# A change to a kernel

A Trainium2 kernel in raw Bass. Each change is traced through the code before it is run; then its result is given, and at the end why.

## The inputs

The reference program's inputs, by name, type and shape:

~~~text
x: float32 [12500, 32]
src: int32 [412500]
dst: int32 [412500]
edge_type_86: int32 [412500]
L0_gnn_attn_w: float32 [64]
L1_gnn_weight: float32 [16, 32, 32]
L1_gnn_w_comp: float32 [86, 16]
L1_gnn_self_loop_weight: float32 [32, 32]
L1_gnn_A1_w: float32 [32, 32]
L1_gnn_A1_b: float32 [32]
L1_gnn_A2_w: float32 [32, 32]
L1_gnn_A2_b: float32 [32]
L1_gnn_rel_emb: float32 [86, 32]
~~~

## The kernel

This version passes the check below. Parts that the changes do not touch are left out, as marked.

~~~python
from contextlib import ExitStack
import concourse.bass as bass
from concourse import mybir
fp32 = mybir.dt.float32
bf16 = mybir.dt.bfloat16
u32 = mybir.dt.uint32
ALU = mybir.AluOpType
ACT = mybir.ActivationFunctionType
AX = mybir.AxisListType
P = 128
N, D, E = 12500, 32, 412500
RELS, BASES = 86, 16
J = 98
NP = P * J
K = 62
GROUPS = 52
T = K * GROUPS
EP = P * T
EB = 512
NEB = EP // EB
SB = 14
SH = SB // 2
# ... lines 23 to 25 left out
KT = T - GROUPS1 * K1
NB = 4
QUADS = GROUPS // NB
F0 = D + 2
W0 = D + 2
R8 = 16
RP = -(-RELS // R8)
SLOTS = RP * R8
# ... lines 34 to 36 left out
STORED = (RP - 1) * W1 + M1 + (RELS - (RP - 1) * R8) * D
CN = 3 * D + SLOTS
CHUNKS = 7
TB = 3
JQ = J // CHUNKS
WC = RELS * D + CN
PB = 512 // D
BIG = 1.0e38
FAR = 4.0e6
SLOPE = 0.01
EPS = 1e-5
assert 2 * (GROUPS - NB + 1) == J and PB == R8 and GROUPS1 % 2 == 0 and 0 < KT < K1
assert E <= EP and T * (P - 1) < E and N <= NP and EP % EB == 0 and J % SB == 0
class Order:
    def __init__(self, engine, sem):
        self.engine, self.sem, self.count = engine, sem, 0
    def done(self, ins):
        ins.then_inc(self.sem, 1)
        self.count += 1
        self.engine.wait_ge(self.sem, self.count)
def build(nc, x, src, dst, etype, attn_w, weight, w_comp, self_w, a1_w, a1_b, a2_w, a2_b, rel_emb, out):
    def dram(name, shape, dt=fp32):
        return nc.dram_tensor(name, shape, dt, kind="Internal").ap()
# ... lines 60 to 65 left out
    feat0_d = dram("layer0_rows", (NP, F0))
# ... lines 67 to 73 left out
    with ExitStack() as ctx:
        def sb(name, shape, dt=fp32):
            return ctx.enter_context(nc.sbuf_tensor(name, shape, dt))
        def sem(name):
            return ctx.enter_context(nc.semaphore(name))
        cont = sb("same_dst_as_before", [P, T])
# ... lines 80 to 90 left out
        identb = sb("identity_b", [P, P], bf16)
# ... lines 92 to 110 left out
        one = sb("chunk_scalars", [P, 16])
        first_u = sb("first_dst_index", [P, 1], u32)
        cedge_u = sb("first_segment_end_index", [P, 1], u32)
        cbase_u = sb("chunk_base_u", [P, 1], u32)
        prev, cnt, full, thr, cbase, cedge, y0init, mnew, mcar, e1, e2, cneg = (one[:, i:i + 1] for i in range(12))
        ylast = sb("last_y_hat", [P, D])
        rel_u = sb("slot_u", [P, R8], u32)
        slots = sb("slot", [P, R8])
        rel = sb("relation_of_edge", [P, 2, K1], u32)
        crow = sb("carry_row", [P, 2 * D])
        cin = sb("carry_in", [P, 3, D + 1])
        cfix = sb("carry_fixed", [P, 2 * D])
        cnb = sb("carry_back", [P, 2, D + 1])
        LOW = 25800
        AW = LOW + T
        arena = sb("arena", [P, AW])
        sdst_e = arena[:, LOW:AW]
        def view(at, shape, dt=None):
            n = 1
            for s in shape:
                n *= s
            assert at + n <= AW
            v = arena[:, at:at + n]
            if dt is not None:
                v = v.bitcast(dt)
                shape = shape[:-1] + [shape[-1] * (2 if dt == bf16 else 1)]
            if len(shape) == 2:
                v = v.rearrange("p (a b) -> p a b", b=shape[1])
            if len(shape) == 3:
                v = v.rearrange("p (a b c) -> p a b c", b=shape[1], c=shape[2])
            return v
        place_at = [0]
        def take(shape, dt=None):
            v = view(place_at[0], shape, dt)
            n = 1
            for size in shape:
                n *= size
            place_at[0] += n
            return v
# ... lines 150 to 158 left out
        place_at[0] = 0
        g0_from_top = view(LOW - NB * K * F0, [NB, K, F0])
        g0 = [g0_from_top[:, NB - 1 - b, :, :] for b in range(NB)]
        feat0 = agg[:, :, :].rearrange("p j c -> p (j c)")[:, 0:J * F0].rearrange("p (j c) -> p j c", c=F0)
        r0 = take([K, W0])
        r0t = take([D + 1, K + 1])
        x0x = take([D + 1, K + 1])
        e0 = take([K])
        el0 = take([K])
        neg0 = take([K])
        tm0 = take([K])
        d0 = take([2 * K])
        ct = take([3 * P])
        cy = take([P])
        cn = take([P])
        cd = take([2 * P])
        cf = take([P])
        tb = view(0, [TB, RP, W1])
        place_at[0] = TB * RP * W1
        hsp = take([J + 1, P], bf16)
        hT = take([TB, P], bf16)
        centered = zeros[:, 0:JQ * D].rearrange("p (j c) -> p j c", c=D)
        squares = zeros[:, JQ * D:2 * JQ * D].rearrange("p (j c) -> p j c", c=D)
        place_at[0] = 0
# ... lines 183 to 195 left out
        ps = ctx.enter_context(nc.psum_tensor("ps", [P, 8, 512], fp32))
        counted = ps[:, 6:8, :].rearrange("p b c -> p (b c)")[:, 0:NEB]
        nidp = ps[:, 7, 512 - J:512]
        by_column = ps[:, 0:7, :].rearrange("p b c -> p (b c)")
        hrow = by_column[:, 0:T].bitcast(u32)
        z0p = by_column[:, 0:T]
        rest = by_column[0:D + 1, 0:WC]
        b0t = ps[:, 0:5, :].rearrange("p b c -> p (b c)")[:, 0:(D + 1) * (K + 1)].rearrange(
            "p (c k) -> p c k", k=K + 1)
        x0b = ps[:, 5, 0:K]
        sdp = ps[:, 6, 0:K]
        neg0p, slope0 = (ps[:, 7, i * K:(i + 1) * K] for i in range(2))
        m0 = ps[:, 7, 2 * K:4 * K + 2].rearrange("p (a k) -> p a k", a=2)
        zp = ps[:, 0:2, :].rearrange("p b c -> p (b c)")[:, 0:D * (K1 + 1)].rearrange("p (c k) -> p c k", k=K1 + 1)
        msp = zp
        zp_tail = ps[:, 0:2, :].rearrange("p b c -> p (b c)")[:, 0:D * (KT + 1)].rearrange(
            "p (c k) -> p c k", k=KT + 1)
        relp = [ps[:, 4 + i, 0:K1] for i in range(2)]
        which = ps[:, 6, 0:K1 * R8].rearrange("p (k a) -> p k a", a=R8)
# ... lines 215 to 221 left out
        s_pool_init = sem("s_pool_init")
        s_set = sem("s_set")
        s_v = sem("s_v")
# ... lines 225 to 230 left out
        s_index_d = sem("s_index_d")
# ... lines 232 to 247 left out
        s_feat0_d = sem("s_feat0_d")
# ... lines 249 to 254 left out
        s_idx_first = sem("s_idx_first")
        s_idx0 = [sem(f"s_idx0_{i}") for i in range(NB)]
        s_g0 = [sem(f"s_g0_{i}") for i in range(NB)]
        s_g0_free = sem("s_g0_free")
        s_d0 = sem("s_d0")
        s_x0 = sem("s_x0")
        s_sde = sem("s_sde")
        s_sdp = sem("s_sdp")
        s_scan0 = sem("s_scan0")
        s_r0 = sem("s_r0")
        s_r0_d = [sem(f"s_r0_d{i}") for i in range(NB)]
        s_r0_free = sem("s_r0_free")
        s_cin = sem("s_cin")
# ... lines 268 to 277 left out
        s_src_d = sem("s_src_d")
# ... lines 279 to 283 left out
        s_identb = sem("s_identb")
        s_wrel = sem("s_wrel")
# ... lines 286 to 314 left out
        STEP = 2 * TB
        ready = [0] + list(range(TB + 1, J - 1, STEP)) + [J]
        PARTS = len(ready) - 1
# ... lines 318 to 320 left out
        AHEAD = 2 * JQ
        ZEROED = 16 * (GROUPS + J // 2)
        INDEX, START = 10, 10
# ... lines 324 to 327 left out
        def edges(ap, lo, hi):
            return ap[lo * T:hi * T].rearrange("(p t) -> p t", t=T)
        def nodes(ap, lo, hi):
            return ap[lo * J:hi * J, :].rearrange("(p j) c -> p j c", j=J)
        def flat(ap):
            return ap.rearrange("p c k -> p (c k)")
        def by_edge(ap):
            return ap[:, :, 1:].rearrange("p c k -> p k c")
        def spread(ap, shape):
            return ap.unsqueeze(len(ap.shape)).to_broadcast(shape)
        block = ctx.enter_context(nc.Block())
        @block.sync
        def _(sp):
# ... lines 341 to 348 left out
            def load_edges(tile, ap, landed):
                ap = ap.bitcast(u32)
                for lo, hi in cuts:
                    sp.dma_start(tile[lo:hi, :], edges(ap, lo, hi)).then_inc(landed, 16)
                sp.dma_start(tile[whole:P, 0:e_rest],
                             ap[whole * T:E].rearrange("(p t) -> p t", p=1)).then_inc(landed, 16)
# ... lines 355 to 360 left out
            src_c = src_d.rearrange("(p t) c -> p (t c)", t=T)
            sp.dma_start(src_c, srci).then_inc(s_src_d, 16)
            sp.wait_ge(s_sdst, 1)
            sp.dma_start(sdst_d.rearrange("(p j) c -> p (j c)", j=J), small[:, :]).then_inc(s_sdst_d, 16)
# ... lines 365 to 368 left out
            sp.dma_start(prev[1:P, :], dst_chunks[0:P - 1, T - 1:T],
                         allow_slow_non_contiguous=True).then_inc(s_prev, 16)
            sp.dma_start(last_d.rearrange("(k c) -> k c", c=1),
                         dst_d.rearrange("(k e) c -> k (e c)", e=EB)[:, EB - 1:EB],
                         allow_slow_non_contiguous=True).then_inc(s_last_d, 16)
            sp.wait_ge(s_last_d, 16)
            sp.dma_start(samples, last_d.partition_broadcast(P)).then_inc(s_samples, 16)
# ... lines 376 to 393 left out
            sp.wait_ge(s_row, 1)
            sp.dma_start(row_d.rearrange("(p t) c -> p (t c)", t=T), rowi).then_inc(s_index_d, 16)
            sp.dma_start(rel_d.rearrange("(p t) c -> p (t c)", t=T), par).then_inc(s_index_d, 16)
            sp.dma_start(end_d[0:1].rearrange("(a b) -> a b", a=1), zeros[0:1, 0:1]).then_inc(s_end_d, 16)
            sp.wait_ge(s_end, 1)
            sp.dma_start(end_d[1:1 + P].rearrange("(p j) -> p j", j=1), end[:, J - 1:J],
                         allow_slow_non_contiguous=True).then_inc(s_end_d, 16)
            sp.wait_ge(s_end_d, 32)
            sp.dma_start(start[:, 0:1], end_d[0:P].rearrange("(p j) -> p j", j=1),
                         allow_slow_non_contiguous=True).then_inc(s_start, 16)
            row_c = row_d.rearrange("(p t) c -> p (t c)", t=T)
            sp.wait_ge(s_z0_d, 16 * J)
            sp.dma_start(z0, z0_d.rearrange("(p t) c -> p (t c)", t=T)).then_inc(s_z0, 16)
            sp.wait_ge(s_wparts, 1)
            high, middle, low = wa, wb, wlow
            for i, part in enumerate((high, middle, low)):
                sp.dma_start(wbias[i:i + 1, :], part[D:D + 1, RELS * D:WC]).then_inc(s_wplaced, 16)
            sp.wait_ge(s_wplaced, 48)
            for to, parts in ((wa, (middle, low, high)), (wb, (low, high, middle))):
                for i, part in enumerate(parts):
                    sp.dma_start(to[(i + 1) * D:(i + 2) * D, :], part[0:D, :]).then_inc(s_wplaced, 16)
            sp.wait_ge(s_src_d, 16)
            z1_h = z1_d.rearrange("(p k t) c -> p k (t c)", p=P, t=K // 2)
            r0_c = r0_d.rearrange("(p t) c -> p t c", t=T)
            def store0(b, g, turn):
                sp.wait_ge(s_r0, g + 1)
                sp.dma_start(r0_c[:, bass.ds(g * K, K), :], r0).then_inc(s_r0_d[b], 16)
                sp.wait_ge(s_r0_d[b], 16 * turn)
                sp.sem_inc(s_r0_free, 1)
                sp.dma_start(z1_h[:, bass.ds(g * 2, 2), :], zeros[:, :].unsqueeze(1).to_broadcast([P, 2, K * D // 2])) \
                    .then_inc(s_zero1_d, 16)
            t_j = table_d.rearrange("(p j r) c -> p j (r c)", j=J, r=RP)
            def clear_unused(g):
                sp.dma_start(t_j[:, bass.ds(g * 2, 2), STORED:RP * W1],
                             zeros[:, 0:RP * W1 - STORED].unsqueeze(1).to_broadcast([P, 2, RP * W1 - STORED])) \
                    .then_inc(s_zero1_d, 16)
            for it in range(0, QUADS - 1):
                for b in range(NB):
                    store0(b, NB * it + b, it + 1)
                    clear_unused(NB * it + b)
                    sp.dma_start(idx[:, b, :], src_c[:, bass.ds((NB * it + b + NB) * K, K)]).then_inc(s_idx0[b], 16)
            for b in range(NB):
                store0(b, GROUPS - NB + b, QUADS)
                if b == 0:
                    clear_unused(GROUPS - NB)
            for b in range(2):
                sp.wait_ge(s_g0[b], 16 * K * QUADS)
                sp.dma_start(idx[:, b, 0:K1], row_c[:, b * K1:(b + 1) * K1]).then_inc(s_idx1[b], 16)
            def store_table(b, n):
                sp.wait_ge(s_ev_act, 6 * n + 12)
                sp.wait_ge(s_ev_dve, 3 * n + 6)
                sp.dma_start(t_j[:, bass.ds(n, 1), 0:STORED].rearrange("p a c -> p (a c)"),
                             tb[:, b, :, :].rearrange("p r c -> p (r c)")[:, 0:STORED]).then_inc(s_tb[b], 16)
# ... lines 447 to 461 left out
            def load1(at, k=K1):
                sp.dma_start(z1[:, 0:k, :], z1_c[:, bass.ds(at, k), :]).then_inc(s_z1, 16)
            def load_rel(b, at, k=K1):
                sp.dma_start(rel[:, b, 0:k], rel_c[:, bass.ds(at, k)]).then_inc(s_rel[b], 16)
            def store1(b, g, turn, k=K1):
                sp.wait_ge(s_r1, g + 1)
                sp.dma_start(r1_c[:, bass.ds(g * K1, k), :], r1[:, 0:k, :]).then_inc(s_r1_d[b], 16)
                sp.wait_ge(s_r1_d[b], 16 * turn)
                sp.sem_inc(s_r1_free, 1)
# ... lines 471 to 493 left out
            for q in range(J // JQ):
                sp.wait_ge(s_out, q + 1)
                at = slice(q * JQ, (q + 1) * JQ)
                for lo, hi in cuts:
                    sp.dma_start(nodes(out, lo, hi)[:, at, :], xt[lo:hi, at, :]).then_inc(s_out_d, 16)
                    stores += 1
                n = min(n_rest - q * JQ, JQ)
# ... lines 501 to 506 left out
            sp.wait_ge(s_zero1_d, ZEROED)
            sp.wait_ge(s_feat0_d, 16)
            sp.wait_ge(s_sdst_d, 16)
            sp.wait_ge(s_yhat_d, 16)
            sp.wait_ge(s_cfix_d, 32)
        @block.gpsimd
        def _(pool):
            def gather(tile, table, index, done):
                pool.indirect_dma_start(tile, None, table, bass.IndirectOffsetOnAxis(ap=index, axis=0)) \
                    .then_inc(done, 16)
            pool.iota(nid_u[:, :], [[1, J]], base=0, channel_multiplier=J).then_inc(s_pool_init, 1)
            pool.iota(cbase_u[:, :], [[0, 1]], base=0, channel_multiplier=T).then_inc(s_pool_init, 1)
            pool.iota(rel_u[:, :], [[1, R8]], base=0, channel_multiplier=0).then_inc(s_pool_init, 1)
            pool.memset(ident[:, :], 0.0).then_inc(s_pool_init, 1)
            pool.wait_ge(s_pool_init, 4)
            pool.affine_select(out=ident[:, :], in_=ident[:, :], compare_op=ALU.not_equal, fill=1.0,
                               base=0, pattern=[[-1, P]], channel_multiplier=1).then_inc(s_pool_init, 1)
            pool.wait_ge(s_feat0_d, 16)
            def first0(b, lo=0, hi=K):
                pool.wait_ge(s_idx_first, 1)
                for k in range(lo, hi):
                    gather(g0[b][:, k, :], feat0_d, idx[:, b, k:k + 1], s_g0[b])
            first0(0)
            first0(1)
            pool.wait_ge(s_index_d, 32)
            first0(2)
            first0(3, 0, INDEX)
# ... lines 534 to 543 left out
            def score_at_start(j):
                pool.indirect_dma_start(z0_d, bass.IndirectOffsetOnAxis(ap=scat[:, j:j + 1], axis=0),
                                        small[:, j:j + 1], None, bounds_check=EP - 1, oob_is_err=False) \
                    .then_inc(s_z0_d, 16)
# ... lines 548 to 553 left out
            first0(3, INDEX + START, K)
            for it in range(1, QUADS):
                for b in range(NB):
                    pool.wait_ge(s_idx0[b], 16 * it)
                    pool.wait_ge(s_g0_free, NB * it + b - 1)
                    pool.nop(nofuse=True)
                    for k in range(K):
                        gather(g0[b][:, k, :], feat0_d, idx[:, b, k:k + 1], s_g0[b])
            def fix(rows, width, all_stored, groups, turn):
                pool.wait_ge(all_stored, groups + 1)
                gather(crow[:, 0:width], rows, cedge_u[:, 0:1], s_crow)
                pool.wait_ge(s_cfix, turn)
                pool.indirect_dma_start(rows, bass.IndirectOffsetOnAxis(ap=cedge_u[:, 0:1], axis=0),
                                        cfix[:, 0:width], None).then_inc(s_cfix_d, 16)
                pool.wait_ge(s_cfix_d, 16 * turn)
            fix(r0_d, W0, s_r0_free, GROUPS, 1)
# ... lines 570 to 603 left out
        def _(act):
# ... lines 605 to 610 left out
            act.wait_ge(s_in, 8 * 16)
            act.activation(dstf, dsti, ACT.Copy).then_inc(s_dstf, 1)
            act.wait_ge(s_pool_init, 5)
            act.activation(identb[:, :], ident[:, :], ACT.Copy).then_inc(s_identb, 1)
            act.wait_ge(s_wps, 1)
            per = 5
            for q in range(0, D, per):
                n = min(per, D - q)
                act.activation(wall[0:D, 0:RELS * D].rearrange("i (r o) -> i o r", o=D)[:, q:q + n, :],
                               ps[0:D, q // per, 0:n * RELS].rearrange("i (o r) -> i o r", r=RELS),
                               ACT.Copy).then_inc(s_wrel, 1)
            act.activation(wall[:, RELS * D + 3 * D:RELS * D + 3 * D + RELS], ps[0:D + 1, 6, 2 * RELS:3 * RELS], ACT.Copy).then_inc(s_wrel, 1)
            act.wait_ge(s_wrel, 8)
            act.wait_ge(s_w, 160)
            act.activation(rest, wall[:, :], ACT.Copy).then_inc(s_wrel, 1)
            act.wait_ge(s_wparts, 1)
            act.wait_ge(s_z0, 16)
            act.activation(z0p, z0, ACT.Copy).then_inc(s_z0p, 1)
            act.wait_ge(s_sde, 1)
            act.activation(sdp, sdst_e[:, 0:K], ACT.Copy).then_inc(s_sdp, 1)
            def soft0(g, u, more):
                b = u % 2
                act.wait_ge(s_d0, g + 1)
                act.activation(x0b, d0[:, K:2 * K], ACT.Exp)
                act.activation(x0x[:, :, 1:K + 1], d0[:, 0:K].unsqueeze(1).to_broadcast([P, D + 1, K]), ACT.Exp) \
                    .then_inc(s_x0, 1)
                if more:
                    act.activation(sdp, sdst_e[:, bass.ds((g + 1) * K, K)], ACT.Copy).then_inc(s_sdp, 1)
                act.wait_ge(s_r0_free, g + 1)
                act.activation(r0[:, :, D + 1], m0[:, b, 1:K + 1], ACT.Copy)
                act.wait_ge(s_scan0, g + 1)
                act.activation(r0[:, :, 0:D + 1], by_edge(r0t), ACT.Copy).then_inc(s_r0, 1)
            for it in range(0, QUADS - 1):
                for u in range(NB):
                    soft0(NB * it + u, u, True)
            for u in range(NB):
                soft0(GROUPS - NB + u, u, u < NB - 1)
            act.wait_ge(s_cd, 1)
            act.activation(cd[0:D + 1, :], cd[0:D + 1, :], ACT.Exp).then_inc(s_cx, 1)
            act.wait_ge(s_ce, 1)
            act.activation(one[:, 9:11], one[:, 9:11], ACT.Exp).then_inc(s_cex, 1)
            def root(c):
                at = slice(ready[c], ready[c + 1])
                act.wait_ge(s_sqrt_in, 1 + c)
                act.activation(rstd[:, at], small[:, at], ACT.Sqrt).then_inc(s_sqrt, 1)
            root(0)
            act.sem_inc(s_ev_act, 6)
            def take_transposed(b):
                act.activation(hT[:, b, :], ps[:, 7, 0:2 * P], ACT.Copy).then_inc(s_hT, 1)
            act.wait_ge(s_tp, 1)
            take_transposed(0)
            def slot(n, b):
# ... lines 663 to 666 left out
                for q in (0, 2, 4):
                    act.wait_ge(s_pbank, 6 * n + q + 1)
                    act.activation(tb[:, b, q, M1:W1], ps[:, q, :], ACT.Copy).then_inc(s_ev_act, 1)
                act.wait_ge(s_pnode, n + 2)
                act.activation(tb[:, b, :, X1:M1], ps[:, 6, 0:2 * D].unsqueeze(1).to_broadcast([P, RP, 2 * D]),
                               ACT.Copy).then_inc(s_ev_act, 1)
                act.activation(tb[:, b, :, 0:X1], ps[:, 6, 3 * D:CN].rearrange("p (r a) -> p r a", a=R8),
                               ACT.Copy).then_inc(s_ev_act, 1)
                act.activation(yhat[:, bass.ds(n, 1), :].rearrange("p a c -> p (a c)"), ps[:, 6, 2 * D:3 * D],
                               ACT.Copy).then_inc(s_ev_act, 1)
            for c in range(PARTS):
                if c == 1:
# ... lines 679 to 687 left out
            def relation(b, turn, k=K1):
                act.wait_ge(s_rel[b], 16 * turn)
                act.activation(relp[b][:, 0:k], rel[:, b, 0:k], ACT.Copy)
            def y_starts(g, k=K1, same=contx, y=zp):
                act.activation(same[:, :, 1:], cont[:, bass.ds(g * K1, k)].unsqueeze(1).to_broadcast([P, D, k]),
                               ACT.Copy)
                act.activation(y[:, :, 0], ylast[:, :], ACT.Copy)
                act.wait_ge(s_z1, 16 * (g + 1))
                act.activation(by_edge(y), z1[:, 0:k, :], ACT.Copy).then_inc(s_zp, 1)
            def edges1(g, b, turn, k=K1, scanned=r1t, k_next=K1, same=contx, y=zp):
                act.wait_ge(s_lg, g + 1)
                act.activation(th[:, 0:k], lg[:, 0:k], ACT.Tanh, scale=float(D) ** -0.5).then_inc(s_th, 1)
                act.wait_ge(s_r1_free, g + 1)
                act.activation(r1[:, 0:k, D:2 * D], g1[:, b, 0:k, X1 + D:M1], ACT.Copy).then_inc(s_self, 1)
                if turn is not None:
                    relation(1 - b, turn, k_next)
                act.wait_ge(s_scan1, g + 1)
                if turn is not None:
                    y_starts(g + 1, k_next, same, y)
                act.activation(r1[:, 0:k, 0:D], by_edge(scanned), ACT.Copy).then_inc(s_r1, 1)
            act.wait_ge(s_yl, 1)
            relation(0, 1)
# ... lines 710 to 717 left out
        def _(pe):
            pe.wait_ge(s_w, 160)
            pe.wait_ge(s_kblk, 1)
            bas = basis.rearrange("b (i o) -> b i o", o=D)
            for q in range(D):
                nc.tensor.matmul(ps[0:D, q // 5, q % 5 * RELS:(q % 5 + 1) * RELS], bas[:, :, q], comp_t[:, :],
                                 start=True, stop=True)
            nc.tensor.matmul(ps[0:D + 1, 6, 2 * RELS:3 * RELS], a1b[:, :], rel_t[:, :], start=True, stop=True) \
                .then_inc(s_wps, 1)
            pe.wait_ge(s_pool_init, 5)
            pe.wait_ge(s_wrel, 8)
            pe.wait_ge(s_cin, 1)
            for i in range(3):
                ins = nc.tensor.transpose(ps[0:D + 1, 0, i * P:(i + 1) * P], cin[:, i, :], ident[:, :])
            ins.then_inc(s_ct, 1)
            pe.wait_ge(s_cback, 1)
            nc.tensor.transpose(ps[:, 1, 0:D + 1], cn[0:D + 1, :], ident[0:D + 1, 0:D + 1])
            nc.tensor.transpose(ps[:, 1, D + 1:2 * D + 2], cy[0:D + 1, :], ident[0:D + 1, 0:D + 1]) \
                .then_inc(s_cb, 1)
            pe.wait_ge(s_h1, 1)
            pe.wait_ge(s_identb, 1)
            pe.wait_ge(s_wplaced, 9 * 16)
            def transpose_slot(n):
                parts = hsp[:, bass.ds(n, 1), :].rearrange("p a c -> p (a c)")
                for i in range(2):
                    ins = nc.tensor.matmul(ps[:, 7, i * P:(i + 1) * P], parts[:, i * P:(i + 1) * P], identb[:, :],
                                           start=True, stop=True)
                ins.then_inc(s_tp, 1)
            transpose_slot(0)
            pe.nop(nofuse=True).then_inc(s_pnode, 1)
            def slot(n, b):
                pe.wait_ge(s_hT, n + 1)
                pe.nop(nofuse=True)
                transpose_slot(n + 1)
                for q in range(6):
                    if q % 2 == 0:
                        pe.wait_ge(s_ev_act, 6 * n + q // 2 + 1)
                    else:
                        pe.wait_ge(s_ev_dve, 3 * n + q // 2 + 1)
                    wide = min(PB, RELS - q * PB) * D
                    at = slice(q * 512, q * 512 + wide)
                    nc.tensor.matmul(ps[:, q, 0:wide], hT[:, b, 0:P], wa[:, at], start=True, stop=False)
                    nc.tensor.matmul(ps[:, q, 0:wide], hT[:, b, P:2 * P], wb[:, at], start=False, stop=True) \
                        .then_inc(s_pbank, 1)
                pe.wait_ge(s_ev_act, 6 * n + 6)
                at = slice(RELS * D, WC)
                nc.tensor.matmul(ps[:, 6, 0:CN], hT[:, b, 0:P], wa[:, at], start=True, stop=False)
# ... lines 765 to 767 left out
            for c in range(PARTS):
                pe.wait_ge(s_h1, c + 1)
                count = cols[c + 1] - cols[c]
                for it in range(0, count // TB):
# ... lines 772 to 782 left out
        def _(v):
# ... lines 784 to 833 left out
            def weighted(half):
                w = wattn[:, half * D:(half + 1) * D].unsqueeze(1).to_broadcast([P, J, D])
                done(v.tensor_tensor(sq0, h0, w, ALU.mult))
# ... lines 837 to 876 left out
            def starts(at):
                done(v.tensor_tensor(nonempty[:, at], start[:, at], end[:, at], ALU.is_lt))
                done(v.tensor_scalar(kcnt[:, at], nonempty[:, at], -FAR, FAR, ALU.mult, ALU.add))
                v.tensor_tensor(scat[:, at], start[:, at], kcnt[:, at], ALU.add).then_inc(s_nodeidx, 1)
# ... lines 881 to 885 left out
            v.wait_ge(s_w, 160)
            v.wait_ge(s_wrel, 9)
            done(v.tensor_copy(wa[0:D + 1, :], rest))
            done(v.tensor_tensor(rest, rest, wa[0:D + 1, :], ALU.subtract))
            done(v.tensor_copy(wb[0:D + 1, :], rest))
            done(v.tensor_tensor(rest, rest, wb[0:D + 1, :], ALU.subtract))
            v.tensor_copy(wlow[:, :], rest).then_inc(s_wparts, 1)
            v.wait_ge(s_wparts, 1)
            v.wait_ge(s_z0p, 1)
            v.wait_ge(s_y0init, 16)
            v.wait_ge(s_nodeidx, 2)
            v.tensor_tensor_scan(sdst_e[:, 0:T], cont[:, :], z0p, y0init, ALU.mult, ALU.add).then_inc(s_sde, 1)
            v.wait_ge(s_sde, 1)
            v.memset(m0[:, 1, K:K + 1], -BIG).then_inc(s_g0_free, 2)
            v.memset(x0x[:, :, 0:1], 0.0)
            v.memset(r0t[:, :, K:K + 1], 0.0).then_inc(s_r0_free, 1)
            v.wait_ge(s_r0_free, 1)
            for it in range(0, QUADS):
                for u in range(NB):
                    g, b = NB * it + u, u % 2
                    at = bass.ds(g * K, K)
                    done(v.tensor_scalar(neg0p, cont[:, at], BIG, -BIG, ALU.mult, ALU.add))
                    v.tensor_copy(neg0, neg0p)
                    v.tensor_copy(b0t[:, :, 0], r0t[:, :, K])
                    v.wait_ge(s_sdp, g + 1)
                    v.wait_ge(s_g0[u], 16 * K * (it + 1))
                    done(v.tensor_tensor(e0, g0[u][:, :, D + 1], sdp, ALU.add))
                    done(v.tensor_scalar(slope0, e0, SLOPE, None, ALU.mult))
                    done(v.tensor_tensor(el0, slope0, e0, ALU.max))
                    v.tensor_copy(m0[:, b, 0:1], m0[:, 1 - b, K:K + 1])
                    done(v.tensor_tensor_scan(m0[:, b, 1:K + 1], neg0p, el0, m0[:, 1 - b, K:K + 1], ALU.add, ALU.max))
                    v.tensor_tensor(d0[:, K:2 * K], el0, m0[:, b, 1:K + 1], ALU.subtract)
                    done(v.tensor_tensor(tm0, m0[:, b, 0:K], neg0, ALU.add))
                    v.tensor_tensor(d0[:, 0:K], tm0, m0[:, b, 1:K + 1], ALU.subtract).then_inc(s_d0, 1)
                    v.wait_ge(s_x0, g + 1)
                    v.tensor_tensor(by_edge(b0t), g0[u][:, :, 0:D + 1], spread(x0b, [P, K, D + 1]), ALU.mult) \
                        .then_inc(s_g0_free, 1)
                    v.wait_ge(s_g0_free, g + 3)
                    v.tensor_tensor_scan(flat(r0t), flat(x0x), flat(b0t), 0.0, ALU.mult, ALU.add).then_inc(s_scan0, 1)
                    v.wait_ge(s_scan0, g + 1)
                    v.wait_ge(s_r0, g + 1)
            F, C = D + 1, P - 1
            v.tensor_copy(cin[:, 0, :], r0t[:, :, K])
            v.tensor_copy(cin[:, 1, :], m0[:, 1, K:K + 1].to_broadcast([P, F]))
            v.tensor_scalar(cin[:, 2, :], thr.to_broadcast([P, F]), BIG, -BIG, ALU.mult, ALU.add).then_inc(s_cin, 1)
            v.tensor_scalar(cneg, cont[:, 0:1], BIG, -BIG, ALU.mult, ALU.add)
            v.memset(cd[0:F, :], 0.0)
# ... lines 933 to 939 left out
            v.tensor_tensor(cd[0:F, 0:C], cf[0:F, 0:C], cy[0:F, 1:P], ALU.subtract)
            v.tensor_tensor(cd[0:F, P:P + C], maxs, cy[0:F, 1:P], ALU.subtract).then_inc(s_cd, 1)
            v.wait_ge(s_cx, 1)
            done(v.tensor_tensor(cf[0:F, 0:C], sums, cd[0:F, P:P + C], ALU.mult))
# ... lines 944 to 950 left out
            v.tensor_tensor(e1, crow[:, F:F + 1], mnew, ALU.subtract)
            v.tensor_tensor(e2, mcar, mnew, ALU.subtract).then_inc(s_ce, 1)
            v.wait_ge(s_cex, 1)
            done(v.tensor_scalar(crow[:, 0:F], crow[:, 0:F], e1, None, ALU.mult))
# ... lines 955 to 959 left out
            def finish(q):
                at, count = slice(ready[q], ready[q + 1]), ready[q + 1] - ready[q]
                wide = [P, count, D]
                xc, sq = centered[:, 0:count, :], squares[:, 0:count, :]
                v.wait_ge(s_agg0[q], 16 * count)
                done(v.reciprocal(small[:, at], agg[:, at, D]))
                done(v.tensor_tensor(small[:, at], small[:, at], nonempty[:, at], ALU.mult))
# ... lines 967 to 970 left out
                def place(first, copies, part):
                    return v.tensor_copy(blocks8[:, :, first:first + copies, :],
                                         part.unsqueeze(2).to_broadcast([P, count, copies, D]))
# ... lines 974 to 982 left out
            def slot(n, b):
                v.wait_ge(s_tb_free, n + 1)
                for q in (1, 3, 5):
                    wide = min(PB, RELS - q * PB) * D
                    v.wait_ge(s_pbank, 6 * n + q + 1)
                    v.tensor_copy(tb[:, b, q, M1:M1 + wide], ps[:, q, 0:wide]).then_inc(s_ev_dve, 1)
# ... lines 989 to 1061 left out
INPUTS = ["x", "src", "dst", "edge_type_86", "L0_gnn_attn_w", "L1_gnn_weight", "L1_gnn_w_comp",
          "L1_gnn_self_loop_weight", "L1_gnn_A1_w", "L1_gnn_A1_b", "L1_gnn_A2_w", "L1_gnn_A2_b", "L1_gnn_rel_emb"]
def kernel(**inputs):
# ... lines 1065 to 1069 left out
    for name in INPUTS:
        a = np.ascontiguousarray(inputs[name])
        arrays[f"in_{name}"] = a
        args.append(nc.dram_tensor(f"in_{name}", a.shape, mybir.dt.from_np(a.dtype), kind="ExternalInput").ap())
    args.append(nc.dram_tensor("out_0", (N, D), fp32, kind="ExternalOutput").ap())
# ... lines 1075 to 1078 left out
~~~

## The check

Each version is built for the chip and then run in the instruction-level simulator with its race detector on. The run must end, and the outputs must be finite and agree with the reference within bounds. A version can fail by a data race, a semaphore race, a deadlock, NaN or inf, wrong values, a read of memory that it has not written, or a refusal by the build. The simulator fills memory that was never written with NaN and refuses most reads of bytes that still belong to an earlier tile.

## Change 1, to the kernel above

~~~diff
--- before.py
+++ after.py
@@ -45,6 +45,18 @@
 FAR = 4.0e6
 SLOPE = 0.01
 EPS = 1e-5
+FROM, PC = 4, 10
+PG = GROUPS - FROM
+KP = K - PC
+NA = 112
+PARTS_A = NP // NA
+QA, IA = 8, 14
+FT = D + 1
+A1, A2, A3 = PARTS_A, PARTS_A + 7, PARTS_A + 11
+TOPS = PARTS_A + 15
+OHB = 3
+CHUNKS0 = PC * QA
+assert PARTS_A * NA == NP and QA * IA == NA and NA == 7 * 16 and TOPS < P and FT * IA <= 512
 assert 2 * (GROUPS - NB + 1) == J and PB == R8 and GROUPS1 % 2 == 0 and 0 < KT < K1
 assert E <= EP and T * (P - 1) < E and N <= NP and EP % EB == 0 and J % SB == 0
 class Order:
@@ -114,6 +126,9 @@
         cbase_u = sb("chunk_base_u", [P, 1], u32)
         prev, cnt, full, thr, cbase, cedge, y0init, mnew, mcar, e1, e2, cneg = (one[:, i:i + 1] for i in range(12))
         ylast = sb("last_y_hat", [P, D])
+        row_of_part_u = sb("row_of_part_u", [P, NA], u32)
+        part_u = sb("partition_u", [P, 1], u32)
+        pcol = sb("partition_scalars", [P, 12])
         rel_u = sb("slot_u", [P, R8], u32)
         slots = sb("slot", [P, R8])
         rel = sb("relation_of_edge", [P, 2, K1], u32)
@@ -162,7 +177,7 @@
         feat0 = agg[:, :, :].rearrange("p j c -> p (j c)")[:, 0:J * F0].rearrange("p (j c) -> p j c", c=F0)
         r0 = take([K, W0])
         r0t = take([D + 1, K + 1])
-        x0x = take([D + 1, K + 1])
+        x0x = take([D, K + 1])
         e0 = take([K])
         el0 = take([K])
         neg0 = take([K])
@@ -173,6 +188,19 @@
         cn = take([P])
         cd = take([2 * P])
         cf = take([P])
+        split = [take([QA, FT * IA // 2], bf16) for _ in range(3)]
+        split = [part.rearrange("p q (f i) -> p q f i", i=IA) for part in split]
+        hot_e = take([PC, P // 2], bf16)
+        hot = take([PC, P // 2], bf16)
+        keys = [take([PG, PC // 2], bf16) for _ in range(4)]
+        spare0 = h[:, :, :].rearrange("p j c -> p (j c)")
+        half_a = NA // 2
+        half_rows = [take([half_a, F0]), spare0[:, 0:half_a * F0].rearrange("p (a c) -> p a c", c=F0)]
+        assert place_at[0] <= LOW - NB * K * F0
+        best = spare0[:, 0:PC * QA * FT].rearrange("p (k q f) -> p k q f", q=QA, f=FT)
+        src_p, m_p, t_p = (sdst_e[:, i * PG * PC:(i + 1) * PG * PC].rearrange("p (g k) -> p g k", k=PC).bitcast(u32)
+                           for i in range(3))
+        tops = sdst_e[:, 3 * PG * PC:3 * PG * PC + 4 * NA].rearrange("p (a n) -> p a n", n=NA)
         tb = view(0, [TB, RP, W1])
         place_at[0] = TB * RP * W1
         hsp = take([J + 1, P], bf16)
@@ -200,12 +228,14 @@
         hrow = by_column[:, 0:T].bitcast(u32)
         z0p = by_column[:, 0:T]
         rest = by_column[0:D + 1, 0:WC]
-        b0t = ps[:, 0:5, :].rearrange("p b c -> p (b c)")[:, 0:(D + 1) * (K + 1)].rearrange(
-            "p (c k) -> p c k", k=K + 1)
-        x0b = ps[:, 5, 0:K]
-        sdp = ps[:, 6, 0:K]
-        neg0p, slope0 = (ps[:, 7, i * K:(i + 1) * K] for i in range(2))
-        m0 = ps[:, 7, 2 * K:4 * K + 2].rearrange("p (a k) -> p a k", a=2)
+        b0t = ps[:, 0:4, :].rearrange("p b c -> p (b c)")[:, 0:D * (K + 1)].rearrange("p (c k) -> p c k", k=K + 1)
+        slope0 = ps[:, 0, 1:K + 1]
+        x0b, sdp, neg0p = (ps[:, 7, i * K:(i + 1) * K] for i in range(3))
+        m0 = ps[:, 7, 3 * K:5 * K + 2].rearrange("p (a k) -> p a k", a=2)
+        den = ps[:, 7, 5 * K + 2:6 * K + 3]
+        row_of_part = ps[:, 7, 6 * K + 3:6 * K + 3 + NA]
+        picked = [ps[:, 4 + i, 0:FT * IA].rearrange("p (f i) -> p f i", i=IA) for i in range(OHB)]
+        turned = [ps[:, 4 + i, :].rearrange("p (k e) -> p k e", e=P) for i in range(OHB)]
         zp = ps[:, 0:2, :].rearrange("p b c -> p (b c)")[:, 0:D * (K1 + 1)].rearrange("p (c k) -> p c k", k=K1 + 1)
         msp = zp
         zp_tail = ps[:, 0:2, :].rearrange("p b c -> p (b c)")[:, 0:D * (KT + 1)].rearrange(
@@ -258,6 +288,15 @@
         s_g0_free = sem("s_g0_free")
         s_d0 = sem("s_d0")
         s_x0 = sem("s_x0")
+        s_x0x = sem("s_x0x")
+        s_cols_in = sem("s_cols_in")
+        s_rows_in = sem("s_rows_in")
+        s_split = sem("s_split")
+        s_hot_e = sem("s_hot_e")
+        s_turned = sem("s_turned")
+        s_hot = sem("s_hot")
+        s_picked = sem("s_picked")
+        s_best = sem("s_best")
         s_sde = sem("s_sde")
         s_sdp = sem("s_sdp")
         s_scan0 = sem("s_scan0")
@@ -402,6 +441,15 @@
             sp.dma_start(start[:, 0:1], end_d[0:P].rearrange("(p j) -> p j", j=1),
                          allow_slow_non_contiguous=True).then_inc(s_start, 16)
             row_c = row_d.rearrange("(p t) c -> p (t c)", t=T)
+            sp.wait_ge(s_src_d, 16)
+            sp.dma_start(src_p, src_c[:, FROM * K:T].rearrange("p (g k) -> p g k", k=K)[:, :, KP:K]) \
+                .then_inc(s_cols_in, 16)
+            sp.wait_ge(s_index_d, 32)
+            sp.wait_ge(s_feat0_d, 16)
+            feat0_a = feat0_d.rearrange("(p a) c -> p a c", a=NA)
+            for i in range(2):
+                sp.dma_start(half_rows[i][0:PARTS_A, :, :], feat0_a[:, i * half_a:(i + 1) * half_a, :]) \
+                    .then_inc(s_rows_in, 16)
             sp.wait_ge(s_z0_d, 16 * J)
             sp.dma_start(z0, z0_d.rearrange("(p t) c -> p (t c)", t=T)).then_inc(s_z0, 16)
             sp.wait_ge(s_wparts, 1)
@@ -437,7 +485,7 @@
                 if b == 0:
                     clear_unused(GROUPS - NB)
             for b in range(2):
-                sp.wait_ge(s_g0[b], 16 * K * QUADS)
+                sp.wait_ge(s_g0[b], 16 * (K + KP * (QUADS - 1)))
                 sp.dma_start(idx[:, b, 0:K1], row_c[:, b * K1:(b + 1) * K1]).then_inc(s_idx1[b], 16)
             def store_table(b, n):
                 sp.wait_ge(s_ev_act, 6 * n + 12)
@@ -521,6 +569,8 @@
             pool.wait_ge(s_pool_init, 4)
             pool.affine_select(out=ident[:, :], in_=ident[:, :], compare_op=ALU.not_equal, fill=1.0,
                                base=0, pattern=[[-1, P]], channel_multiplier=1).then_inc(s_pool_init, 1)
+            pool.iota(row_of_part_u[:, :], [[1, NA]], base=0, channel_multiplier=0).then_inc(s_pool_init, 1)
+            pool.iota(part_u[:, :], [[0, 1]], base=0, channel_multiplier=1).then_inc(s_pool_init, 1)
             pool.wait_ge(s_feat0_d, 16)
             def first0(b, lo=0, hi=K):
                 pool.wait_ge(s_idx_first, 1)
@@ -557,7 +607,7 @@
                     pool.wait_ge(s_idx0[b], 16 * it)
                     pool.wait_ge(s_g0_free, NB * it + b - 1)
                     pool.nop(nofuse=True)
-                    for k in range(K):
+                    for k in range(KP):
                         gather(g0[b][:, k, :], feat0_d, idx[:, b, k:k + 1], s_g0[b])
             def fix(rows, width, all_stored, groups, turn):
                 pool.wait_ge(all_stored, groups + 1)
@@ -631,20 +681,25 @@
             def soft0(g, u, more):
                 b = u % 2
                 act.wait_ge(s_d0, g + 1)
-                act.activation(x0b, d0[:, K:2 * K], ACT.Exp)
-                act.activation(x0x[:, :, 1:K + 1], d0[:, 0:K].unsqueeze(1).to_broadcast([P, D + 1, K]), ACT.Exp) \
-                    .then_inc(s_x0, 1)
                 if more:
                     act.activation(sdp, sdst_e[:, bass.ds((g + 1) * K, K)], ACT.Copy).then_inc(s_sdp, 1)
                 act.wait_ge(s_r0_free, g + 1)
                 act.activation(r0[:, :, D + 1], m0[:, b, 1:K + 1], ACT.Copy)
+                act.activation(x0b, d0[:, K:2 * K], ACT.Exp).then_inc(s_x0, 1)
+                act.activation(x0x[:, :, 1:K + 1], d0[:, 0:K].unsqueeze(1).to_broadcast([P, D, K]), ACT.Exp) \
+                    .then_inc(s_x0x, 1)
                 act.wait_ge(s_scan0, g + 1)
                 act.activation(r0[:, :, 0:D + 1], by_edge(r0t), ACT.Copy).then_inc(s_r0, 1)
-            for it in range(0, QUADS - 1):
-                for u in range(NB):
-                    soft0(NB * it + u, u, True)
-            for u in range(NB):
-                soft0(GROUPS - NB + u, u, u < NB - 1)
+            def take_turned(n):
+                for i in range(OHB):
+                    at = slice(4 * i, min(4 * i + 4, PC))
+                    act.wait_ge(s_turned, OHB * n + i + 1)
+                    act.activation(hot[0:TOPS, at, :], turned[i][0:TOPS, 0:at.stop - at.start, :], ACT.Copy) \
+                        .then_inc(s_hot, 1)
+            for g in range(GROUPS):
+                if FROM <= g + 1 < GROUPS:
+                    take_turned(g + 1 - FROM)
+                soft0(g, g % NB, g < GROUPS - 1)
             act.wait_ge(s_cd, 1)
             act.activation(cd[0:D + 1, :], cd[0:D + 1, :], ACT.Exp).then_inc(s_cx, 1)
             act.wait_ge(s_ce, 1)
@@ -725,7 +780,27 @@
             nc.tensor.matmul(ps[0:D + 1, 6, 2 * RELS:3 * RELS], a1b[:, :], rel_t[:, :], start=True, stop=True) \
                 .then_inc(s_wps, 1)
             pe.wait_ge(s_pool_init, 5)
-            pe.wait_ge(s_wrel, 8)
+            pe.wait_ge(s_wrel, 9)
+            pe.wait_ge(s_identb, 1)
+            pe.wait_ge(s_split, 1)
+            for n in range(PG):
+                pe.wait_ge(s_hot_e, n + 1)
+                for k in range(PC):
+                    ins = nc.tensor.matmul(turned[k // 4][0:TOPS, k % 4, :], hot_e[:, k, 0:TOPS], identb[:, :],
+                                           start=True, stop=True)
+                    if k % 4 == 3 or k == PC - 1:
+                        ins.then_inc(s_turned, 1)
+                pe.wait_ge(s_hot, OHB * (n + 1))
+                for k in range(PC):
+                    for q in range(QA):
+                        c = QA * k + q
+                        if c >= OHB:
+                            pe.wait_ge(s_best, CHUNKS0 * n + c - OHB + 1)
+                        to = picked[c % OHB]
+                        nc.tensor.matmul(to, hot[0:PARTS_A, k, :], split[0][0:PARTS_A, q, :, :], start=True, stop=False)
+                        nc.tensor.matmul(to, hot[0:PARTS_A, k, :], split[1][0:PARTS_A, q, :, :], start=False, stop=False)
+                        nc.tensor.matmul(to, hot[0:TOPS, k, :], split[2][0:TOPS, q, :, :], start=False, stop=True) \
+                            .then_inc(s_picked, 1)
             pe.wait_ge(s_cin, 1)
             for i in range(3):
                 ins = nc.tensor.transpose(ps[0:D + 1, 0, i * P:(i + 1) * P], cin[:, i, :], ident[:, :])
@@ -891,6 +966,60 @@
             done(v.tensor_tensor(rest, rest, wb[0:D + 1, :], ALU.subtract))
             v.tensor_copy(wlow[:, :], rest).then_inc(s_wparts, 1)
             v.wait_ge(s_wparts, 1)
+            v.wait_ge(s_pool_init, 7)
+            pf, at1, at2, at3, ge1, ge2, ge3, ge4, c1, c2, c3, call = (pcol[:, i:i + 1] for i in range(12))
+            v.tensor_scalar(tops[:, 0, :].bitcast(u32), row_of_part_u[:, :], 4, None, ALU.logical_shift_right)
+            v.tensor_scalar(tops[:, 1, :].bitcast(u32), row_of_part_u[:, :], 2, None, ALU.logical_shift_right)
+            v.tensor_scalar(tops[:, 2, :].bitcast(u32), row_of_part_u[:, :], 3, None, ALU.bitwise_and)
+            done(v.tensor_copy(pf, part_u[:, :]))
+            done(v.tensor_scalar(tops[:, 1, :].bitcast(u32), tops[:, 1, :].bitcast(u32), 3, None, ALU.bitwise_and))
+            for i, (to, first) in enumerate(((ge1, A1), (ge2, A2), (ge3, A3), (ge4, TOPS))):
+                v.tensor_scalar(to, pf, float(first), None, ALU.is_ge)
+                if i < 3:
+                    v.tensor_scalar((at1, at2, at3)[i], pf, -float(first), None, ALU.add)
+                    done(v.tensor_copy(tops[:, 3, :], tops[:, i, :].bitcast(u32)))
+                    done(v.tensor_copy(tops[:, i, :], tops[:, 3, :]))
+            v.tensor_copy(row_of_part, row_of_part_u[:, :]).then_inc(s_v, 1)
+            order.count += 1
+            v.wait_ge(s_v, order.count)
+            for to, lo, hi in ((c1, ge1, ge2), (c2, ge2, ge3), (c3, ge3, ge4), (call, ge1, ge4)):
+                done(v.tensor_tensor(to, lo, hi, ALU.subtract))
+                done(v.tensor_scalar(to, to, BIG, None, ALU.mult))
+            for i, (at, c) in enumerate(((at1, c1), (at2, c2), (at3, c3))):
+                done(v.tensor_scalar(tops[:, i, :], tops[:, i, :], at, None, ALU.is_equal))
+                done(v.tensor_scalar(tops[:, i, :], tops[:, i, :], c, None, ALU.mult))
+            done(v.tensor_tensor(tops[:, 0, :], tops[:, 0, :], tops[:, 1, :], ALU.add))
+            done(v.tensor_tensor(tops[:, 0, :], tops[:, 0, :], tops[:, 2, :], ALU.add))
+            done(v.tensor_scalar(tops[:, 0, :], tops[:, 0, :], call, None, ALU.subtract))
+            done(v.tensor_copy(split[2][96:P, :, :, :], tops[96:P, 0, :].rearrange("p (q i) -> p q i", i=IA)
+                               .unsqueeze(2).to_broadcast([P - 96, QA, FT, IA])))
+            v.wait_ge(s_cols_in, 16)
+            done(v.tensor_scalar(m_p, src_p, 4, None, ALU.logical_shift_right))
+            done(v.tensor_scalar(t_p, m_p, 9363.0, None, ALU.mult))
+            done(v.tensor_scalar(t_p, t_p, 16, None, ALU.logical_shift_right))
+            v.tensor_copy(keys[0], t_p)
+            v.scalar_tensor_tensor(out=keys[1], in0=t_p, scalar=-7.0, in1=m_p, op0=ALU.mult, op1=ALU.add) \
+                .then_inc(s_v, 1)
+            order.count += 1
+            v.wait_ge(s_v, order.count)
+            v.tensor_scalar(t_p, src_p, 2, None, ALU.logical_shift_right)
+            done(v.tensor_scalar(m_p, src_p, 3, None, ALU.bitwise_and))
+            done(v.tensor_scalar(t_p, t_p, 3, None, ALU.bitwise_and))
+            v.tensor_copy(keys[2], t_p)
+            done(v.tensor_copy(keys[3], m_p))
+            v.wait_ge(s_rows_in, 32)
+            rows = [half_rows[i][0:PARTS_A, :, :].rearrange("p (q i) c -> p q c i", i=IA) for i in range(2)]
+            for part in range(3):
+                for i in range(2):
+                    at = slice(i * QA // 2, (i + 1) * QA // 2)
+                    to = split[part][0:PARTS_A, at, :, :]
+                    v.tensor_copy(to[:, :, 0:D, :], rows[i][:, :, 0:D, :])
+                    done(v.tensor_copy(to[:, :, D, :], rows[i][:, :, D + 1, :]))
+                    if part < 2:
+                        v.tensor_tensor(rows[i][:, :, 0:D, :], rows[i][:, :, 0:D, :], to[:, :, 0:D, :], ALU.subtract)
+                        done(v.tensor_tensor(rows[i][:, :, D + 1, :], rows[i][:, :, D + 1, :], to[:, :, D, :],
+                                             ALU.subtract))
+            v.memset(pcol[:, 0:1], 0.0).then_inc(s_split, 1)
             v.wait_ge(s_z0p, 1)
             v.wait_ge(s_y0init, 16)
             v.wait_ge(s_nodeidx, 2)
@@ -900,30 +1029,54 @@
             v.memset(x0x[:, :, 0:1], 0.0)
             v.memset(r0t[:, :, K:K + 1], 0.0).then_inc(s_r0_free, 1)
             v.wait_ge(s_r0_free, 1)
-            for it in range(0, QUADS):
-                for u in range(NB):
-                    g, b = NB * it + u, u % 2
-                    at = bass.ds(g * K, K)
-                    done(v.tensor_scalar(neg0p, cont[:, at], BIG, -BIG, ALU.mult, ALU.add))
-                    v.tensor_copy(neg0, neg0p)
-                    v.tensor_copy(b0t[:, :, 0], r0t[:, :, K])
-                    v.wait_ge(s_sdp, g + 1)
-                    v.wait_ge(s_g0[u], 16 * K * (it + 1))
-                    done(v.tensor_tensor(e0, g0[u][:, :, D + 1], sdp, ALU.add))
-                    done(v.tensor_scalar(slope0, e0, SLOPE, None, ALU.mult))
-                    done(v.tensor_tensor(el0, slope0, e0, ALU.max))
-                    v.tensor_copy(m0[:, b, 0:1], m0[:, 1 - b, K:K + 1])
-                    done(v.tensor_tensor_scan(m0[:, b, 1:K + 1], neg0p, el0, m0[:, 1 - b, K:K + 1], ALU.add, ALU.max))
-                    v.tensor_tensor(d0[:, K:2 * K], el0, m0[:, b, 1:K + 1], ALU.subtract)
-                    done(v.tensor_tensor(tm0, m0[:, b, 0:K], neg0, ALU.add))
-                    v.tensor_tensor(d0[:, 0:K], tm0, m0[:, b, 1:K + 1], ALU.subtract).then_inc(s_d0, 1)
-                    v.wait_ge(s_x0, g + 1)
-                    v.tensor_tensor(by_edge(b0t), g0[u][:, :, 0:D + 1], spread(x0b, [P, K, D + 1]), ALU.mult) \
-                        .then_inc(s_g0_free, 1)
-                    v.wait_ge(s_g0_free, g + 3)
-                    v.tensor_tensor_scan(flat(r0t), flat(x0x), flat(b0t), 0.0, ALU.mult, ALU.add).then_inc(s_scan0, 1)
-                    v.wait_ge(s_scan0, g + 1)
-                    v.wait_ge(s_r0, g + 1)
+            def one_hot(n):
+                for key, lo, hi in zip(keys, (0, A1, A2, A3), (A1, A2, A3, TOPS)):
+                    ins = v.tensor_tensor(hot_e[:, :, lo:hi], spread(key[:, n, :], [P, PC, hi - lo]),
+                                          row_of_part[:, 0:hi - lo].unsqueeze(1).to_broadcast([P, PC, hi - lo]),
+                                          ALU.is_equal)
+                ins.then_inc(s_hot_e, 1)
+            def pick(n, to):
+                for k in range(PC):
+                    for q in range(QA):
+                        c = QA * k + q
+                        v.wait_ge(s_picked, CHUNKS0 * n + c + 1)
+                        v.tensor_reduce(best[:, k, q, :], picked[c % OHB], AX.X, ALU.max).then_inc(s_best, 1)
+                v.wait_ge(s_best, CHUNKS0 * (n + 1))
+                found = best.rearrange("p k q f -> p k f q")
+                v.tensor_reduce(to[:, :, 0:D], found[:, :, 0:D, :], AX.X, ALU.max)
+                done(v.tensor_reduce(to[:, :, D + 1], found[:, :, D, :], AX.X, ALU.max))
+            for g in range(GROUPS):
+                b, u, it = g % 2, g % NB, g // NB
+                ahead = FROM <= g + 1 < GROUPS
+                if ahead:
+                    one_hot(g + 1 - FROM)
+                done(v.tensor_scalar(neg0p, cont[:, g * K:(g + 1) * K], BIG, -BIG, ALU.mult, ALU.add))
+                v.tensor_copy(neg0, neg0p)
+                v.tensor_copy(b0t[:, :, 0], r0t[:, 0:D, K])
+                v.tensor_copy(den[:, 0:1], r0t[:, D, K:K + 1])
+                v.wait_ge(s_sdp, g + 1)
+                v.wait_ge(s_g0[u], 16 * (K + KP * it))
+                done(v.tensor_tensor(e0, g0[u][:, :, D + 1], sdp, ALU.add))
+                done(v.tensor_scalar(slope0, e0, SLOPE, None, ALU.mult))
+                done(v.tensor_tensor(el0, slope0, e0, ALU.max))
+                v.tensor_copy(m0[:, b, 0:1], m0[:, 1 - b, K:K + 1])
+                done(v.tensor_tensor_scan(m0[:, b, 1:K + 1], neg0p, el0, m0[:, 1 - b, K:K + 1], ALU.add, ALU.max))
+                v.tensor_tensor(d0[:, K:2 * K], el0, m0[:, b, 1:K + 1], ALU.subtract)
+                done(v.tensor_tensor(tm0, m0[:, b, 0:K], neg0, ALU.add))
+                v.tensor_tensor(d0[:, 0:K], tm0, m0[:, b, 1:K + 1], ALU.subtract).then_inc(s_d0, 1)
+                v.wait_ge(s_x0, g + 1)
+                v.tensor_copy(den[:, 1:K + 1], x0b)
+                v.tensor_tensor(by_edge(b0t), g0[u][:, :, 0:D], spread(x0b, [P, K, D]), ALU.mult) \
+                    .then_inc(s_g0_free, 1)
+                v.wait_ge(s_g0_free, g + 3)
+                v.wait_ge(s_x0x, g + 1)
+                v.tensor_tensor_scan(r0t[:, D, :], x0x[:, 0, :], den, 0.0, ALU.mult, ALU.add)
+                v.tensor_tensor_scan(flat(r0t[:, 0:D, :]), flat(x0x), flat(b0t), 0.0, ALU.mult, ALU.add) \
+                    .then_inc(s_scan0, 1)
+                v.wait_ge(s_scan0, g + 1)
+                v.wait_ge(s_r0, g + 1)
+                if ahead:
+                    pick(g + 1 - FROM, g0[(g + 1) % NB][:, KP:K, :])
             F, C = D + 1, P - 1
             v.tensor_copy(cin[:, 0, :], r0t[:, :, K])
             v.tensor_copy(cin[:, 1, :], m0[:, 1, K:K + 1].to_broadcast([P, F]))
~~~

### Trace

1. Hunks in order.
- Constants: `PG`=48, `KP`=52, `NA`=112, `PARTS_A`=112, `FT`=33, `A1,A2,A3`=112,119,123, `TOPS`=127, `CHUNKS0`=80.
- New SBUF tensors `row_of_part_u`, `part_u`, `pcol`.
- `x0x` shrinks to [32,63].
- Arena gains `split`, `hot_e`, `hot`, `keys`, `half_rows[0]`. `half_rows[1]` and `best` alias `h`. `src_p`, `m_p`, `t_p`, `tops` alias `sdst_e`.
- PSUM: `b0t` in banks 0-3, `slope0` inside it; `x0b, sdp, neg0p, m0, den, row_of_part` all in bank 7; `picked` and `turned` both in banks 4-6.
- Nine new semaphores.
- SP: loads `src_p` and `half_rows`.
- SP: final `s_g0` count.
- Pool: two more iotas.
- Pool: 52 gathers per group from `it`=1.
- ACT: `soft0` reordered, `take_turned` added.
- PE: a 48-trip loop of one-hot transposes and picks.
- DVE: set-up of keys and splits.
- DVE: main loop rewritten, with `one_hot` and `pick`.

2. Space. Takes before `split`: 2108+2079+2016+4·62+124+384+128+128+256+128 = 7599 words. New: 3·8·231=5544, 640+640, 4·240=960, 56·34=1904, total 17287. The limit is 25800−8432=17368, so the assert holds with 81 words spare. `sdst_e` use is 3·480+448=1888 ≤ 3224. Bank 7 ends at 6·62+3+112=487 ≤ 512. `b0t` is 2016 ≤ 2048 columns; `picked` is 462 ≤ 512. The new tensors add 500 bytes per partition; the SBUF total cannot be formed from the printed lines.

3. Gather counts. Buffer u gets 62 gathers at `it`=0 and 52 afterwards. DVE waits `16 * (K + KP * it)`: 992, 1824, ..., and 16·686 at `it`=12, which equals SP's `16 * (K + KP * (QUADS - 1))`. Pool's wait `s_g0_free >= NB*it+b-1` for group g needs 2+(g−3) increments, which is the multiply of group g−4. `pick` writes columns 52..61 of `g0[(g+1)%4]`, the gathers write 0..51: disjoint. Column D is no longer read, so `pick` not writing it is harmless.

4. `s_pool_init`. It now reaches 7. ACT and PE still wait for 5, meant as `affine_select` done. The two iotas follow with no wait, so 5 is met by the right increment only if Pool instructions complete in order. The Trainium skill's PSUM page calls the GpSimd queue strict FIFO, while its GPSIMD page warns that cores run ahead into the next instruction. Each core still serves its instructions in turn, so no fault is shown; a semaphore complaint stays possible.

5. Bank 7, ACT against DVE inside `soft0`. ACT, after `s_d0 >= g+1`, writes `sdp`, reads `m0`, then writes `x0b` with `then_inc(s_x0, 1)`. DVE after its `s_d0` increment goes straight to `v.wait_ge(s_x0, g + 1)`, so it is out of bank 7 until ACT's last bank-7 access completes. DVE's read of `sdp` for g precedes `s_d0`. The next trip begins after `s_r0`. The first `sdp` write follows `s_sde`, while DVE runs `v.memset(m0[:, 1, K:K + 1], -BIG)` and the trip-0 write of `neg0p` before `v.wait_ge(s_sdp, 1)`. `m0` and `neg0p` were in bank 7 and `sdp` in bank 6; now all share bank 7. ACT waits only on `s_sde`, and DVE passes the same wait. Both engines can therefore write bank 7 at once, on all quadrants. The Trainium skill's PSUM page states that two engines on one bank and quadrant collide even at disjoint columns. This is an unordered pair, before trip 0 finishes.

6. Earlier set-up in bank 7. `v.tensor_copy(row_of_part, ...)` follows `s_wparts`. ACT's `z0p` write, also after `s_wparts`, spans 3224 columns, banks 0-6, so bank 7 is clear. `counted` and `nidp` are used in lines left out; no claim is made on them.

7. Banks 4-6, trip n=0. `z0p` lies there; the scan reading it completes (`s_sde`) before `one_hot(0)` at g=3, and PE waits `s_hot_e >= 1`. PE then writes k=0..3 to bank 4 (`s_turned`=1), k=4..7 to bank 5, k=8,9 to bank 6 (`s_turned`=3). ACT reads bank 4 at count 1 while PE writes bank 5: different banks. PE waits `s_hot >= 3` before overwriting with `picked[0]`. For c ≥ 3 it waits `s_best >= c-2`, the reduce of chunk c−3 in the same bank. That closes.

8. Trip n=1 over the tail of trip 0. `turned` overwrites banks read by reduces 77..79. `pick` has `v.wait_ge(s_best, CHUNKS0 * (n + 1))`, and `one_hot(1)` comes later on DVE, with PE waiting `s_hot_e >= 2`. ACT's rewrite of `hot` follows `s_turned`=4, after DVE saw `s_picked`=80, all pick matmuls done. `hot_e` is rewritten after the same waits. Ordered, and the same holds at n=47 (g=50).

9. Progress. At g=3: DVE `one_hot(0)`, PE transposes, ACT `take_turned(0)` then `soft0(3)`. PE runs three chunks, stalls on `s_best`, and DVE reaches `pick` after `s_r0 >= 4`, which needs no PE work. `s_sdp` for g+1 is raised in `soft0(g)`. No cycle.

10. Same-engine neighbours on DVE. `v.tensor_copy(den[:, 1:K + 1], x0b)` has no increment; the following multiply's wait `s_g0_free >= g+3` precedes the scan. `v.tensor_copy(b0t[:, :, 0], ...)` writes columns 0, 63, ...; `slope0` is 1..62, disjoint. In set-up, `t_p` is shifted after the `s_v` wait. `v.memset(pcol[:, 0:1], 0.0)` raises `s_split` after a `done`. The write to `split[2][96:P]` is overwritten on 96..111 later, after `done`.

11. SP loads. `src_p` writes `sdst_e` before the scan does, and DVE has consumed it by then. `half_rows` overwrite the low arena and `h` after only `s_src_d`, `s_index_d`, `s_feat0_d` and earlier waits. The earlier takes at offset 0 (lines 150-158) and the readers of `h` and `samples` are left out; no verdict rests on them.

12. Operand legality. DVE instructions with `row_of_part`, `picked`, `den`, `x0b` each take one PSUM tensor input. `v.tensor_copy(den..., x0b)` has one input, fp32 output. Matmul outputs start at partition 0, at most 462 columns. The product 781·9363 is below 2^24, so the division by 7 is exact. The penalty rows give 0 on a match (3·BIG−BIG would not arise: a partition has one nonzero c) and −1e38 otherwise, at most three summed, −3e38, below the fp32 maximum of 3.4e38; a feature added does not overflow. Finite.

13. Weighing. Counts, space and the PE pipeline close. The open fault is step 5: ACT's first `sdp` write and DVE's `m0` memset and `neg0p` write share bank 7, both released by `s_sde` with nothing between them. The detector may catch this only when the accesses overlap in time, but both start from the same increment. The `s_pool_init` matter of step 4 comes earlier but is only possible. Forecast: a PSUM bank conflict, reported as a data race.

Verdict before the run: it fails with a data race (chance of passing: 30 in 100).

### Result

The version failed with a data race.

~~~text
PsumBankConflict: PSUM bank conflict (core 0): DVE WRITE(ps) and the earlier Activation WRITE(ps) both use PSUM bank 7, partitions 0-31, and nothing orders them: the earlier instruction is Activation instruction #17 and engine DVE is only synchronized with Activation instructions through #16.
Prior Instruction I-22342 : ACT Activation wait:S[s_sde]>=1 out=[dt.float32@ps_set+3646:[[4096, 128], [1, 62]]] in=[dt.float32@arena_set+25800:[[29024, 128], [1, 62]], 0, 1, 0] func=ActivationFunctionType.Copy  update:S[s_sdp]++1
Current Instruction I-44996 : DVE Memset out=[dt.float32@ps_set+3895:[[4096, 128], [1, 1]]] mode=Const constant=4271273625  update:S[s_g0_free]+=2
~~~

## Trying a fix

Step 5 found this fault. The message's Activation write at `ps` offset 3646 is the first `sdp` copy, and the DVE memset at 3895 is `m0[:, 1, K:K + 1]`; both follow `s_sde`. DVE must wait for `s_sdp` before touching bank 7.

~~~diff
--- before.py
+++ after.py
@@ -1026,4 +1026,5 @@
             v.tensor_tensor_scan(sdst_e[:, 0:T], cont[:, :], z0p, y0init, ALU.mult, ALU.add).then_inc(s_sde, 1)
             v.wait_ge(s_sde, 1)
+            v.wait_ge(s_sdp, 1)
             v.memset(m0[:, 1, K:K + 1], -BIG).then_inc(s_g0_free, 2)
             v.memset(x0x[:, :, 0:1], 0.0)
~~~

The wait puts the memset and trip 0's `neg0p` and `den` writes after ACT's first `sdp` copy. That copy needs only `s_sde`, already raised by the scan, so no cycle forms and no count changes. Later `sdp` copies precede `s_x0`, which DVE awaits. The risk left is what this early stop hid: 48 pick rounds, values from padded feature rows, and buffers whose uses lie in left-out lines. Chance of passing: 66 in 100.

The patched version passed the check.

The run confirms that the wait orders the reported pair and that the padded rows and left-out lines, about which the forecast could only guess, hid no failure under this check; the patched version was not run on a chip. The patch cures the fault. It gives up the overlap of the first `sdp` copy with the three memsets and the trip-0 `neg0p` work; the `x0x` and `r0t` memsets did not need the wait, being outside PSUM.

## Why change 1 failed

The rule is in the Trainium skill's page "PSUM — Partial Sum Buffer": two engines must not access one bank and quadrant at once, even at disjoint columns. Before the change, `sdp = ps[:, 6, 0:K]` kept ScalarE's first copy out of the bank that VectorE was setting up.

A chip is exposed too: by that page, overlapping writes raise a collision error and are mostly dropped; whether these two overlap in time on a chip was not tried.

The trace in hindsight. Step 5 decided it: it named the reported pair.

Step 9 is false in "`s_r0 >= 4`, which needs no PE work": `take_turned(0)` precedes `soft0(3)` and waits for `s_turned` up to 3, the transposes. Only the pick matmuls are not needed, so no cycle follows.

Step 13's doubt, "only when the accesses overlap in time", is settled: the message objects that nothing orders them. Step 4's `s_pool_init` doubt was not reported, and the patched version keeps those waits. Steps 6 and 11 met left-out lines and claimed nothing on them.

To carry over. When a change repacks PSUM tensors into one bank, check every pair of engines that now shares a quadrant of it, including the set-up accesses before the loop. A semaphore that releases both engines does not order them with each other, and disjoint columns of the bank do not keep them apart.
